# A change to a kernel

A Trainium2 kernel in Tile for eight cores. Each change is traced through the code before it is run; then its result is given, and at the end why.

## The inputs

From the reference program:

~~~python
kernel_name = 'mk_seq_postln_d1_jaxref_r4_942cfd'
~~~

The reference program's inputs, by name, type and shape, before any split over the cores:

~~~text
L0_attn_x: bfloat16 [4, 2048, 256]
L0_attn_sin: bfloat16 [1369, 16]
L0_attn_cos: bfloat16 [1369, 16]
L0_attn_w_qkv: bfloat16 [256, 768]
L0_attn_b_qkv: bfloat16 [768]
L0_attn_w_proj: bfloat16 [256, 256]
L0_attn_b_proj: bfloat16 [256]
L0_ffn_w_gate: bfloat16 [704, 256]
L0_ffn_w_up: bfloat16 [704, 256]
L0_ffn_w_down: bfloat16 [256, 704]
~~~

## The kernel

This version passes the check below.

~~~python
import concourse.bass as bass
import concourse.tile as tile
from concourse import mybir
from concourse.masks import make_identity
F32 = mybir.dt.float32
BF16 = mybir.dt.bfloat16
I32 = mybir.dt.int32
ALU = mybir.AluOpType
ACTF = mybir.ActivationFunctionType
AX = mybir.AxisListType
N_TOK, C, H, DH = 2048, 256, 16, 16
N_ROPE = 1369
PREFIX = N_TOK - N_ROPE
OWN = N_TOK // 2
INTER = 704
GROUP = [list(range(8))]
ALL = ("core_a", "core_b", "hbm")
def input_shard_spec():
    return {
        "L0_attn_x": (("core_a", "core_b"), None, None),
        "L0_ffn_w_gate": (ALL, None),
        "L0_ffn_w_up": (ALL, None),
        "L0_ffn_w_down": (ALL, None),
    }
def kernel(tc, ins, outs):
    nc = tc.nc
    x = ins["L0_attn_x"]
    cos, sin = ins["L0_attn_cos"], ins["L0_attn_sin"]
    w_qkv, b_qkv = ins["L0_attn_w_qkv"], ins["L0_attn_b_qkv"]
    w_proj, b_proj = ins["L0_attn_w_proj"], ins["L0_attn_b_proj"]
    w_gate, w_up, w_down = ins["L0_ffn_w_gate"], ins["L0_ffn_w_up"], ins["L0_ffn_w_down"]
    out = outs[0]
    V, S, G, T, SY = nc.vector, nc.scalar, nc.gpsimd, nc.tensor, nc.sync
    from contextlib import ExitStack
    with ExitStack() as es:
        pool = lambda **k: es.enter_context(tc.tile_pool(**k))
        cst = pool(name="cst", bufs=1)
        dram = pool(name="dram", bufs=1, space=bass.MemoryType.DRAM)
        wk = pool(name="wk", bufs=3)
        pP = pool(name="pP", bufs=16)
        psS = es.enter_context(tc.psum_pool(name="psS", bufs=3))
        psO = es.enter_context(tc.psum_pool(name="psO", bufs=1))
        psM = es.enter_context(tc.psum_pool(name="psM", bufs=1))
        pid = SY.partition_id()
        half = pid % 2
        vpid = V.partition_id()
        vhalf = vpid % 2
        es.enter_context(tc.manual_schedule())
        csn = cst.tile([128, 2, 16, DH], BF16, name="csn")
        p0, j0 = PREFIX // 16, PREFIX % 16
        for i in range(2):
            V.memset(csn[0 : p0 + 1, i], 1.0 - i)
        xn = cst.tile([128, 16, C], BF16, name="xn")
        xv = x[0, :, :].rearrange("(p j) c -> p j c", j=16)
        wqkv = cst.tile([128, 2, 3 * C], BF16, name="wqkv")
        wv_ = w_qkv[:, :].rearrange("(c p) n -> p c n", p=128)
        bqkv = cst.tile([1, 3 * C], BF16, name="bqkv")
        bv_bc = cst.tile([128, C], BF16, name="bv_bc")
        bp_bc = cst.tile([128, C], BF16, name="bp_bc")
        wp = cst.tile([128, 2, C], BF16, name="wp")
        wgu = cst.tile([88, 2, C], BF16, name="wgu")
        wd = cst.tile([32, INTER], BF16, name="wd")
        for i, src in ((0, cos), (1, sin)):
            S.dma_start(
                out=csn[p0 + 1 : 128, i],
                in_=src[16 - j0 : N_ROPE, :].rearrange("(p j) d -> p j d", j=16),
            )
        for i, src in ((0, cos), (1, sin)):
            S.dma_start(out=csn[p0 : p0 + 1, i, j0:16, :], in_=src[0 : 16 - j0, :].unsqueeze(0))
        S.dma_start(out=wqkv[:, :, 0 : 2 * C], in_=wv_[:, :, 0 : 2 * C])
        for q in range(4):
            hf = half if q < 2 else (1 - half)
            SY.dma_start(
                out=xn[:, q * 4 : q * 4 + 4, :],
                in_=xv[:, bass.ds(hf * 8 + (q % 2) * 4, 4), :],
            )
            if q == 0:
                SY.dma_start(out=bqkv[:], in_=b_qkv[:].unsqueeze(0))
        S.dma_start(out=wqkv[:, :, 2 * C : 3 * C], in_=wv_[:, :, 2 * C : 3 * C])
        SY.dma_start(out=bv_bc[:], in_=b_qkv[2 * C : 3 * C].partition_broadcast(128))
        SY.dma_start(out=bp_bc[:], in_=b_proj[:].partition_broadcast(128))
        SY.dma_start(out=wp[:], in_=w_proj[:, :].rearrange("(c p) n -> p c n", p=128))
        SY.dma_start(out=wgu[:, 0, :], in_=w_gate[:, :])
        SY.dma_start(out=wgu[:, 1, :], in_=w_up[:, :])
        SY.dma_start(out=wd[:], in_=w_down[:, :])
        ident = cst.tile([128, 128], BF16, name="ident")
        make_identity(nc, ident[:])
        identf = cst.tile([128, 128], F32, name="identf")
        one1 = cst.tile([1, 1], BF16, name="one1")
        G.memset(one1[:], 1.0)
        warm = cst.tile([1, 1], F32, name="warm")
        S.activation(warm[:], one1[:], ACTF.Exp)
        mhalf = cst.tile([128, 8], F32, name="mhalf")
        xT = [cst.tile([128, 2, 512], BF16, name=f"xT{i}") for i in range(4)]
        Tt = [cst.tile([128, 512], BF16, name=f"Tt{i}") for i in range(4)]
        KT = [[cst.tile([128, 512], BF16, name=f"KT{h}_{i}") for i in range(4)] for h in range(4)]
        QT = [[cst.tile([128, 512], BF16, name=f"QT{h}_{i}") for i in range(2)] for h in range(4)]
        vA = [cst.tile([128, 4, H, 32], BF16, name=f"vA{i}") for i in range(4)]
        tn = [cst.tile([128, 4, 4, 2, DH], BF16, name=f"tn{i}") for i in range(4)]
        bx = cst.tile([128, 8, C], F32, name="bx")
        bias_row = cst.tile([1, 2, H, 32], BF16, name="bias_row")
        wQK = [cst.tile([128, 2, H, 32], BF16, name=f"wqk{i}") for i in range(2)]
        bqk = cst.tile([128, 8], F32, name="bqk")
        def spread(eng, dst, src):
            eng.tensor_copy(dst[..., 0:16], src)
            eng.tensor_scalar(out=dst[..., 16:24], in0=src[..., 8:16], scalar1=-1.0, scalar2=0.0, op0=ALU.mult, op1=ALU.add)
            eng.tensor_copy(dst[..., 24:32], src[..., 0:8])
        for i in range(2):
            b_ = bqkv[:, i * C : (i + 1) * C].rearrange("p (h d) -> p h d", d=DH)
            d_ = bias_row[:, i]
            G.tensor_copy(d_[:, :, 0:16], b_)
            G.tensor_scalar(out=d_[:, :, 16:24], in0=b_[:, :, 8:16], scalar1=-1.0, scalar2=0.0, op0=ALU.mult, op1=ALU.add)
            G.tensor_copy(d_[:, :, 24:32], b_[:, :, 0:8])
        G.tensor_copy(identf[:], ident[:])
        G.memset(mhalf[:], -0.5)
        for k in range(4):
            G.memset(vA[k][:, :, :, 16:32], 0.0)
            G.memset(vA[k][:, :, :, 16:17], 1.0)
        def w_prep(i, hs):
            for c in range(2):
                src = wqkv[:, c, i * C : (i + 1) * C].rearrange("p (h d) -> p h d", d=DH)[:, hs]
                d_ = wQK[i][:, c, hs]
                V.tensor_copy(d_[:, :, 0:16], src)
                V.tensor_scalar(out=d_[:, :, 16:24], in0=src[:, :, 8:16], scalar1=-1.0, scalar2=None, op0=ALU.mult)
                V.tensor_copy(d_[:, :, 24:32], src[:, :, 0:8])
        dup = cst.tile([128, 4, 2, DH], BF16, name="dup")
        idv = ident[:].rearrange("p (g e d) -> p g e d", g=4, e=2)
        for e in range(2):
            V.tensor_tensor(out=dup[:, :, e, :], in0=idv[:, :, 0, :], in1=idv[:, :, 1, :], op=ALU.add)
        def psum(slot, shape, dt, name):
            if slot == "S":
                return psS.tile(shape, dt, name=name, tag="S")
            return psM.tile(shape, dt, name=name, tag="M")
        def tn_build(pc):
            hf = vhalf if pc < 2 else (1 - vhalf)
            for i in range(2):
                V.tensor_copy(
                    tn[pc][:, :, :, i, :],
                    csn[:, i, bass.ds(hf * 8 + (pc % 2) * 4, 4), :].unsqueeze(2).to_broadcast([128, 4, 4, DH]),
                )
        def do_T(pc, eng, slot="S"):
            ps = psum(slot, [128, 4, 128], BF16, "tps")
            for j in range(4):
                T.transpose(ps[:, j, :], tn[pc][:, j].rearrange("p g i d -> p (g i d)"), ident[:])
            f = S.copy if eng == "S" else V.tensor_copy
            f(Tt[pc][:], ps[:].rearrange("p j t -> p (j t)"))
        def do_xT(pc, eng, slot="S"):
            ps = psum(slot, [128, 2, 4, 128], BF16, "xps")
            for j in range(4):
                for c in range(2):
                    T.transpose(ps[:, c, j, :], xn[:, pc * 4 + j, c * 128 : c * 128 + 128], ident[:])
            f = S.copy if eng == "S" else V.tensor_copy
            f(xT[pc][:], ps[:].rearrange("p c j t -> p c (j t)"))
        def qk_mm(i, hg, pc, slot):
            ps = psum(slot, [128, 512], F32, "qkps")
            for c in range(2):
                T.matmul(
                    ps[:], lhsT=wQK[i][:, c, hg * 4 : hg * 4 + 4, :].rearrange("p h e -> p (h e)"),
                    rhs=xT[pc][:, c, :], start=(c == 0), stop=(c == 1),
                )
            return ps
        def do_K(hg, pc, slot="M"):
            k_evac(hg, pc, qk_mm(1, hg, pc, slot))
        def k_evac(hg, pc, ps):
            V.scalar_tensor_tensor(
                out=KT[hg][pc][:], in0=ps[:], scalar=bqk[:, 4 + hg : 5 + hg], in1=Tt[pc][:], op0=ALU.add, op1=ALU.mult
            )
        def gen_Q(hg, pc, slot="M", eng="V"):
            yield ("M", 0)
            ps = qk_mm(0, hg, pc, slot)
            yield ("E", us(512))
            qq = wk.tile([128, 512], BF16, name="qq", tag="qq")
            V.scalar_tensor_tensor(
                out=qq[:], in0=ps[:], scalar=bqk[:, hg : hg + 1], in1=Tt[pc][:], op0=ALU.add, op1=ALU.mult
            )
            yield ("M", 0)
            ps2 = psum(slot, [128, 512], F32, "qdps")
            T.matmul(ps2[:], lhsT=dup[:].rearrange("p g e d -> p (g e d)"), rhs=qq[:], start=True, stop=True)
            yield ("E", us(512))
            (S.copy if eng == "S" else V.tensor_copy)(QT[hg][pc][:], ps2[:])
        def do_TX(pc):
            ps0 = psM.tile([128, 512], BF16, name="tps", tag="M")
            ps1 = psO.tile([128, 1024], BF16, name="xps", tag="O")
            for j in range(4):
                T.transpose(ps0[:, j * 128 : j * 128 + 128], tn[pc][:, j].rearrange("p g i d -> p (g i d)"), ident[:])
            for j in range(4):
                for c in range(2):
                    o = (c * 4 + j) * 128
                    T.transpose(ps1[:, o : o + 128], xn[:, pc * 4 + j, c * 128 : c * 128 + 128], ident[:])
            V.tensor_copy(Tt[pc][:], ps0[:])
            V.tensor_copy(xT[pc][:], ps1[:].rearrange("p (c t) -> p c t", c=2))
        def do_V4(pc):
            ps = psS.tile([128, 4, C], F32, name="vps", tag="S")
            for j in range(4):
                for c in range(2):
                    T.matmul(
                        ps[:, j], lhsT=xT[pc][:, c, j * 128 : j * 128 + 128],
                        rhs=wqkv[:, c, 2 * C : 3 * C], start=(c == 0), stop=(c == 1),
                    )
            V.tensor_tensor(
                out=vA[pc][:, :, :, 0:16], in0=ps[:].rearrange("p j (h d) -> p j h d", d=DH),
                in1=bv_bc[:].rearrange("p (h d) -> p h d", d=DH).unsqueeze(1).to_broadcast([128, 4, H, DH]), op=ALU.add,
            )
        us = lambda n: (70 + n) / 960.0
        def gen_quant(src, dst, P, nb, tg, half_scale=False, over=False):
            n = nb * 16
            yield ("D", us(n) + 0.4)
            am = wk.tile([P, nb], F32, name="am" + tg, tag="am" + tg)
            sc = wk.tile([P, nb], F32, name="sc" + tg, tag="sc" + tg)
            rc = wk.tile([P, nb], F32, name="rc" + tg, tag="rc" + tg)
            v = src if over else wk.tile([P, nb, 16], F32, name="v" + tg, tag="v" + tg)[:]
            m = wk.tile([P, nb, 16], F32, name="m" + tg, tag="m" + tg)
            bc = lambda t: t[:].unsqueeze(2).to_broadcast([P, nb, 16])
            V.tensor_reduce(out=am[:], in_=src, axis=AX.X, op=ALU.max, apply_absolute_value=True)
            V.tensor_scalar(out=sc[:], in0=am[:], scalar1=(1.0 / 6.0) * (1 + 4e-7), scalar2=1e-12, op0=ALU.mult, op1=ALU.max)
            V.reciprocal(rc[:], sc[:])
            yield ("D", us(n))
            V.tensor_tensor(out=v, in0=src, in1=bc(rc), op=ALU.mult)
            yield ("D", us(n / 2))
            V.tensor_scalar(out=m[:].bitcast(I32), in0=v.bitcast(I32), scalar1=0x7F800000, scalar2=None, op0=ALU.bitwise_and)
            yield ("D", us(n / 2))
            V.tensor_scalar(out=m[:], in0=m[:], scalar1=1.0, scalar2=1.5 * 2.0**22, op0=ALU.max, op1=ALU.mult)
            yield ("D", us(n))
            V.tensor_tensor(out=v, in0=v, in1=m[:], op=ALU.add)
            yield ("D", us(n))
            V.tensor_tensor(out=v, in0=v, in1=m[:], op=ALU.subtract)
            yield ("D", us(n))
            V.scalar_tensor_tensor(out=dst, in0=v, scalar=0.5 if half_scale else 1.0, in1=bc(sc), op0=ALU.mult, op1=ALU.mult)
        blk = lambda ap: ap.rearrange("p (b e) -> p b e", e=16)
        mine = cst.tile([128, 544], BF16, name="mine")
        every = cst.tile([128, 8, 544], BF16, name="every")
        DB = [(0, 128), (128, 256), (256, 352), (352, 480), (480, 608), (608, 704)]
        def gen_weights():
            gq = cst.tile([88, 2, C], BF16, name="gq")
            dq = cst.tile([32, INTER], BF16, name="dq")
            for i in range(2):
                yield from gen_quant(blk(wgu[:, i, :]), blk(gq[:, i, :]), 88, 16, "x", half_scale=(i == 1))
            wdf = wk.tile([32, INTER], F32, name="h", tag="h")
            G.tensor_copy(wdf[:], wd[:])
            yield from gen_quant(blk(wdf[:]), blk(dq[:]), 32, 44, "h", over=True)
            yield ("M", 0)
            ps = psM.tile([128, 544], BF16, name="wps", tag="M")
            for i in range(2):
                for c in range(2):
                    T.transpose(ps[:, (i * 2 + c) * 88 : (i * 2 + c + 1) * 88], gq[:, i, c * 128 : c * 128 + 128], ident[0:88, 0:88])
            for c, (a, b) in enumerate(DB):
                T.transpose(ps[0 : b - a, 352 + c * 32 : 384 + c * 32], dq[:, a:b], ident[0:32, 0:32])
            yield ("E", 1.2)
            V.memset(mine[96:128, :], 0.0)
            V.tensor_copy(mine[:, 0:352], ps[:, 0:352])
            for c, (a, b) in enumerate(DB):
                V.tensor_copy(mine[0 : b - a, 352 + c * 32 : 384 + c * 32], ps[0 : b - a, 352 + c * 32 : 384 + c * 32])
            with tc.collective(replica_groups=GROUP, shared_outs=[every[:]], sems=1) as cc:
                (recv,) = cc.sems
                cc.remote_dma_broadcast_einops(every[:], mine[:], remote_sem=recv, repeat="R p f -> S p R f")
                cc.wait_inc(recv, 16, acquire=[every[:]])
        CH = [(0, 256), (256, 256), (512, 128), (640, 128), (768, 128), (896, 128)]
        order = [(0, 0), (1, 0), (0, 1), (0, 2), (0, 3), (1, 1), (1, 2), (1, 3)] + [(ci, hg) for ci in (2, 3, 4, 5) for hg in range(4)]
        steps = []
        for n, (ci, hg) in enumerate(order):
            q0, Q = CH[ci]
            KS = 512 // Q
            for ktg in range(16 // KS):
                for pr in range(2):
                    steps.append((ci, q0, Q, hg, ktg * KS, KS, pr))
        NP = len(steps) // 2
        rsum = cst.tile([128, OWN // 128, H], F32, name="rsum")
        sts, Ps, ops, onat = {}, {}, {}, {}
        def emit_S(i):
            if i >= len(steps):
                return
            ci, q0, Q, hg, kt0, KS, pr = steps[i]
            for b in act + list(bg):
                if isinstance(b, Bg) and b.next and b.key in ((hg, "K"), (hg, "Q", q0 // 512)):
                    flush_m()
                    b.run()
            s = psS.tile([128, 2, 512], F32, name="sT", tag="S")
            qc = q0 % 512
            for k in range(KS):
                for gi in range(2):
                    r = 32 * (2 * pr + gi)
                    kt = kt0 + k
                    T.matmul(
                        s[:, gi, k * Q : (k + 1) * Q],
                        lhsT=KT[hg][kt // 4][r : r + 32, (kt % 4) * 128 : (kt % 4) * 128 + 128],
                        rhs=QT[hg][q0 // 512][r : r + 32, qc : qc + Q], start=True, stop=True,
                    )
            sts[i] = s
        def emit_E(i):
            p = pP.tile([128, 2, 512], BF16, name="pT", tag="P")
            S.activation(p[:], sts.pop(i)[:], ACTF.Exp, scale=0.25)
            Ps[i] = p
        def emit_PV(g):
            ci, q0, Q, hg, kt0, KS, _ = steps[2 * g]
            if kt0 == 0:
                if "oT" not in ops:
                    ops["oT"] = psO.tile([128, 2, 256], F32, name="oT", tag="O")
                ops[ci, hg] = ops["oT"][:, order.index((ci, hg)) % 2]
            o = ops[ci, hg]
            for k in range(KS):
                for pr in range(2):
                    p = Ps[2 * g + pr]
                    for gi in range(2):
                        h4 = 2 * pr + gi
                        kt = kt0 + k
                        T.matmul(
                            o[32 * h4 : 32 * h4 + 32, 0:Q], lhsT=vA[kt // 4][:, kt % 4, hg * 4 + h4, :],
                            rhs=p[:, gi, k * Q : (k + 1) * Q], start=(kt == 0), stop=(kt == 15),
                        )
            del Ps[2 * g], Ps[2 * g + 1]
            return kt0 + KS == 16
        def mtile(shape, dt, name):
            if tail_mode:
                return psS.tile(shape, dt, name=name, tag="S")
            return psM.tile(shape, dt, name=name, tag="M")
        def gen_finish_hg(ci, hg):
            q0, Q = CH[ci]
            nt = Q // 128
            o = ops.pop((ci, hg))
            if hg == 0:
                onat[ci] = wk.tile([128, nt, C], BF16, name="onat", tag="onat", bufs=4)
            yield ("D", us(Q))
            osb = wk.tile([128, Q], F32, name="osb", tag="osb")
            V.tensor_copy(osb[:], o[:, 0:Q])
            yield ("M", 0)
            ps = mtile([128, nt, 4, 32], F32, "onps")
            for t in range(nt):
                T.transpose(ps[:, t].rearrange("p g e -> p (g e)"), osb[:, t * 128 : t * 128 + 128], identf[:])
            yield ("E", 0.5)
            rc = rsum[:, q0 // 128 : q0 // 128 + nt, hg * 4 : hg * 4 + 4]
            V.reciprocal(rc, ps[:, :, :, 16])
            V.tensor_tensor(
                out=onat[ci][:, :, hg * 64 : hg * 64 + 64].rearrange("p t (g d) -> p t g d", d=DH),
                in0=ps[:, :, :, 0:16], in1=rc.unsqueeze(3).to_broadcast([128, nt, 4, DH]), op=ALU.mult,
            )
        tail_mode = []
        obs, left = {}, {}
        def gen_ln(src, dst, tg):
            yield ("D", us(256) + 0.3)
            st6 = wk.tile([128, 6], F32, name="st6" + tg, tag="st6" + tg)
            mv = wk.tile([128, 2], F32, name="mv" + tg, tag="mv" + tg)
            rs = wk.tile([128, 1], F32, name="rs" + tg, tag="rs" + tg)
            V.bn_stats(st6[:], src)
            V.bn_aggr(mv[:], st6[:])
            V.tensor_scalar(out=rs[:], in0=mv[:, 1:2], scalar1=1e-5, scalar2=None, op0=ALU.add)
            G.tensor_tensor(out=rs[:], in0=rs[:], in1=mhalf[:, 0:1], op=ALU.pow)
            yield ("L", 0.9)
            yield ("D", us(256))
            V.tensor_scalar(out=dst, in0=src, scalar1=mv[:, 0:1], scalar2=rs[:], op0=ALU.subtract, op1=ALU.mult)
        def send_out(ci):
            q0, Q = CH[ci]
            nt, j = Q // 128, q0 // 128
            every_o = wk.tile([128, 8, nt, C], BF16, name="every_o", tag="every_o", bufs=1)
            with tc.collective(replica_groups=GROUP, shared_outs=[every_o[:]], sems=1) as cc:
                (recv,) = cc.sems
                cc.remote_dma_broadcast_einops(
                    every_o[:].rearrange("p r t c -> p r (t c)"), obs[ci][:].rearrange("p t c -> p (t c)"),
                    remote_sem=recv, repeat="R p f -> S p R f",
                )
                cc.wait_inc(recv, 16, acquire=[every_o[:]])
            dst = out[:, :, :].rearrange("b (p h j) c -> p b h j c", h=2, p=128)
            last = ci == len(CH) - 1
            for r in range(8):
                e = S if last and r % 2 else SY
                e.dma_start(out=dst[:, r // 2, r % 2, j : j + nt, :], in_=every_o[:, r])
        def gen_ffn(ci, t, later, split=None):
            q0, Q = CH[ci]
            nt, j = Q // 128, q0 // 128 + t
            if t == 0:
                obs[ci] = wk.tile([128, nt, C], BF16, name="ob", tag="ob", bufs=3)
                left[ci] = nt
            yield ("M", 0)
            on = onat[ci]
            ps = mtile([128, 2, 128], BF16, "otps")
            for c in range(2):
                T.transpose(ps[:, c, :], on[:, t, c * 128 : c * 128 + 128], ident[:])
            yield ("E", us(128))
            oTb = wk.tile([128, 2, 128], BF16, name="oTb", tag="oTb")
            V.tensor_copy(oTb[:], ps[:])
            yield ("M", 0)
            yp = mtile([128, C], F32, "yp")
            for c in range(2):
                T.matmul(yp[:], lhsT=oTb[:, c, :], rhs=wp[:, c, :], start=(c == 0), stop=(c == 1))
            yield ("E", us(256))
            y = wk.tile([128, C], F32, name="y", tag="y")
            V.tensor_tensor(out=y[:], in0=yp[:], in1=bx[:, j, :], op=ALU.add)
            x1 = wk.tile([128, C], F32, name="x1", tag="x1")
            yield from gen_ln(y[:], x1[:], "a")
            xq = wk.tile([128, C], BF16, name="xq", tag="xq")
            yield from gen_quant(blk(x1[:]), blk(xq[:]), 128, 16, "x")
            yield ("M", 0)
            ps = mtile([128, 2, 128], BF16, "xqps")
            for c in range(2):
                T.transpose(ps[:, c, :], xq[:, c * 128 : c * 128 + 128], ident[:])
            yield ("E", us(128))
            xqT = wk.tile([128, 2, 128], BF16, name="xqT", tag="xqT")
            V.tensor_copy(xqT[:], ps[:])
            h = wk.tile([128, INTER], F32, name="h", tag="h")
            hq = wk.tile([128, INTER], BF16, name="hq", tag="hq")
            hqT = wk.tile([128, 6, 128], BF16, name="hqT", tag="hqT")
            if split is not None:
                y2 = psM.tile([128, C], F32, name="y2", tag="M")
                for s in range(2):
                    split(gen_half(s, xqT, h, hq, hqT, y2))
            for s in range(2 if split is None else 0):
                yield ("G", 2 * us(352))
                gu = psS.tile([128, 2, 512], F32, name="gu", tag="S")
                for i in range(2):
                    for c in range(2):
                        o = (i * 2 + c) * 88
                        T.matmul(
                            gu[:, i, 0:352], lhsT=xqT[:, c, :], rhs=every[:, 4 * s : 4 * s + 4, o : o + 88],
                            start=(c == 0), stop=(c == 1),
                        )
                def fin(gu=gu, s=s):
                    th = wk.tile([128, 352], F32, name="th", tag="th")
                    S.activation(th[:], gu[:, 0, 0:352], ACTF.Tanh, scale=0.5)
                    def rest():
                        V.scalar_tensor_tensor(
                            out=th[:], in0=th[:], scalar=1.0, in1=gu[:, 0, 0:352], op0=ALU.add, op1=ALU.mult
                        )
                        V.tensor_tensor(out=h[:, s * 352 : s * 352 + 352], in0=th[:], in1=gu[:, 1, 0:352], op=ALU.mult)
                    return rest
                later(fin)
            yield ("W", 0)
            if split is None:
                yield from gen_down(h, hq, hqT)
                yield ("M", 0)
                y2 = mtile([128, C], F32, "y2")
                for c in range(6):
                    mm_down(y2, hqT, c)
                yield ("E", us(256))
            else:
                yield ("D", us(256))
            z = wk.tile([128, C], F32, name="z", tag="y")
            V.tensor_tensor(out=z[:], in0=y2[:], in1=x1[:], op=ALU.add)
            yield from gen_ln(z[:], obs[ci][:, t], "b")
            left[ci] -= 1
            if left[ci] == 0:
                send_out(ci)
        def mm_down(y2, hqT, c):
            a, b = DB[c]
            T.matmul(
                y2[:].rearrange("p (r n) -> p r n", r=8), lhsT=hqT[0 : b - a, c, :],
                rhs=every[0 : b - a, :, 352 + c * 32 : 384 + c * 32], start=(c == 0), stop=(c == 5),
            )
        def gen_half(s, xqT, h, hq, hqT, y2):
            n = 352
            yield ("G", 0.9)
            gu = psS.tile([128, 2, 512], F32, name="gu", tag="S")
            for i in range(2):
                for c in range(2):
                    o = (i * 2 + c) * 88
                    T.matmul(
                        gu[:, i, 0:n], lhsT=xqT[:, c, :], rhs=every[:, 4 * s : 4 * s + 4, o : o + 88],
                        start=(c == 0), stop=(c == 1),
                    )
            yield ("A", 0.35)
            th = wk.tile([128, n], F32, name="th", tag="th")
            S.activation(th[:], gu[:, 0, 0:n], ACTF.Tanh, scale=0.5)
            yield ("D", us(n))
            V.scalar_tensor_tensor(out=th[:], in0=th[:], scalar=1.0, in1=gu[:, 0, 0:n], op0=ALU.add, op1=ALU.mult)
            yield ("R", us(n))
            hv = h[:, s * n : s * n + n]
            V.tensor_tensor(out=hv, in0=th[:], in1=gu[:, 1, 0:n], op=ALU.mult)
            hb = blk(hv)
            am = wk.tile([128, 22], F32, name="amt", tag="amt", bufs=2)
            rc = wk.tile([128, 22], F32, name="rct", tag="rct", bufs=2)
            m = wk.tile([128, n], F32, name="mt", tag="mt", bufs=2)
            bc = lambda t_: t_[:].unsqueeze(2).to_broadcast([128, 22, 16])
            yield ("D", us(n))
            V.tensor_reduce(out=am[:], in_=hb, axis=AX.X, op=ALU.max, apply_absolute_value=True)
            yield ("D", 0.09)
            V.tensor_scalar(out=am[:], in0=am[:], scalar1=(1.0 / 6.0) * (1 + 4e-7), scalar2=1e-12, op0=ALU.mult, op1=ALU.max)
            yield ("D", 0.2)
            V.reciprocal(rc[:], am[:])
            yield ("D", us(n))
            V.tensor_tensor(out=hb, in0=hb, in1=bc(rc), op=ALU.mult)
            yield ("A", 0.35)
            S.activation(m[:], hv, ACTF.Abs, scale=2.0**22)
            yield ("D", us(n))
            V.scalar_tensor_tensor(out=hv, in0=m[:], scalar=1.5 * 2.0**22, in1=hv, op0=ALU.max, op1=ALU.add)
            yield ("D", us(n))
            V.scalar_tensor_tensor(out=hv, in0=m[:], scalar=1.5 * 2.0**22, in1=hv, op0=ALU.max, op1=ALU.subtract)
            yield ("D", us(n))
            V.scalar_tensor_tensor(
                out=blk(hq[:, s * n : s * n + n]), in0=hb, scalar=-1.0, in1=bc(am), op0=ALU.mult, op1=ALU.mult
            )
            yield ("M", 0.35)
            ps = mtile([128, 3, 128], BF16, "hqps")
            for c in range(3):
                a, b = DB[3 * s + c]
                T.transpose(ps[0 : b - a, c, :], hq[:, a:b], ident[:])
            yield ("E", us(256))
            V.tensor_copy(hqT[:, 3 * s : 3 * s + 2, :], ps[:, 0:2, :])
            S.copy(hqT[0:96, 3 * s + 2, :], ps[0:96, 2, :])
            yield ("P", 0.65)
            for c in range(3):
                mm_down(y2, hqT, 3 * s + c)
        def gen_down(h, hq, hqT):
            yield from gen_quant(blk(h[:]), blk(hq[:]), 128, 44, "h", over=True)
            yield ("M", 0)
            ps = mtile([128, 6, 128], BF16, "hqps")
            for c, (a, b) in enumerate(DB):
                T.transpose(ps[0 : b - a, c, :], hq[:, a:b], ident[:])
            yield ("E", us(384))
            for c in (0, 3):
                V.tensor_copy(hqT[:, c : c + 2, :], ps[:, c : c + 2, :])
                V.tensor_copy(hqT[0:96, c + 2, :], ps[0:96, c + 2, :])
        from collections import deque
        clk = {"act": 0.0, "dve": 0.0, "m": 0.0}
        bg = deque()
        pri, act = [], []
        class Bg:
            def __init__(self, make, key=None):
                self.key = key
                self.wait = 0
                self.ready = 0.0
                self.after = None
                self.gen = make(self)
                self.step()
            def step(self):
                self.next = next(self.gen, None)
            def run(self):
                while self.next:
                    self.step()
        def flush_m(extra=()):
            for b in list(pri) + list(act) + list(extra):
                while b.next and b.next[0] == "E":
                    b.next = next(b.gen, None)
            clk["m"] = 0.0
        tn_build(0)
        def tx_half(e):
            ps0 = psM.tile([128, 256], BF16, name="tps", tag="M")
            ps = psS.tile([128, 512], BF16, name="xps", tag="S")
            for j in range(2):
                T.transpose(
                    ps0[:, j * 128 : j * 128 + 128], tn[0][:, 2 * e + j].rearrange("p g i d -> p (g i d)"), ident[:]
                )
            for j in range(2):
                for c in range(2):
                    o = (c * 2 + j) * 128
                    T.transpose(ps[:, o : o + 128], xn[:, 2 * e + j, c * 128 : c * 128 + 128], ident[:])
            S.copy(Tt[0][:, e * 256 : e * 256 + 256], ps0[:])
            V.tensor_copy(xT[0][:, :, e * 256 : e * 256 + 256], ps[:].rearrange("p (c t) -> p c t", c=2))
        def qk_half(i, e, ps):
            for c in range(2):
                T.matmul(
                    ps, lhsT=wQK[i][:, c, 0:4, :].rearrange("p h e -> p (h e)"),
                    rhs=xT[0][:, c, e * 256 : e * 256 + 256], start=(c == 0), stop=(c == 1),
                )
        def rope_half(i, e, ps):
            sl = slice(e * 256, e * 256 + 256)
            dst = KT[0][0][:, sl] if i else wk.tile([128, 512], BF16, name="qq", tag="qq")[:, 0:256]
            V.scalar_tensor_tensor(
                out=dst, in0=ps, scalar=bqk[:, 4 * i : 4 * i + 1], in1=Tt[0][:, sl], op0=ALU.add, op1=ALU.mult
            )
            return dst
        def dup_half(e, qq, f):
            ps = psM.tile([128, 256], F32, name="qdps", tag="M")
            T.matmul(ps[:], lhsT=dup[:].rearrange("p g e d -> p (g e d)"), rhs=qq, start=True, stop=True)
            f(QT[0][0][:, e * 256 : e * 256 + 256], ps[:])
        tx_half(0)
        w_prep(0, slice(0, 4))
        w_prep(1, slice(0, 4))
        bps = psO.tile([128, 8], F32, name="bps", tag="O")
        for i in range(2):
            for hg in range(4):
                T.matmul(
                    bps[:, i * 4 + hg : i * 4 + hg + 1],
                    lhsT=bias_row[:, i, hg * 4 : hg * 4 + 4, :].rearrange("p h e -> p (h e)"),
                    rhs=one1[:], start=True, stop=True,
                )
        V.tensor_copy(bqk[:], bps[:])
        ps = psS.tile([128, 2, 512], F32, name="qkh", tag="S")
        qk_half(0, 0, ps[:, 0, 0:256])
        qk_half(1, 0, ps[:, 1, 0:256])
        qq0 = rope_half(0, 0, ps[:, 0, 0:256])
        rope_half(1, 0, ps[:, 1, 0:256])
        tx_half(1)
        dup_half(0, qq0, S.copy)
        tn_build(1)
        emit_S(0)
        ps = psS.tile([128, 2, 512], F32, name="qkh", tag="S")
        qk_half(1, 1, ps[:, 0, 0:256])
        rope_half(1, 1, ps[:, 0, 0:256])
        emit_S(1)
        do_TX(1)
        emit_S(2)
        emit_S(3)
        do_K(0, 1, "M")
        tn_build(2)
        def more_weights():
            w_prep(0, slice(4, 16))
            w_prep(1, slice(4, 16))
        def second_q():
            ps = psM.tile([128, 256], F32, name="qkh2", tag="M")
            qk_half(0, 1, ps[:])
            dup_half(1, rope_half(0, 1, ps[:]), V.tensor_copy)
        early = {
            0: [(1.3, lambda: do_TX(2))],
            1: [(0.75, lambda: do_K(0, 2)), (1.0, lambda: tn_build(3))],
            2: [(1.3, lambda: do_TX(3))],
            3: [(0.75, lambda: do_K(0, 3))],
            5: [(1.2, lambda: do_V4(0))],
            4: [(1.3, lambda: (more_weights(), second_q()))],
            7: [(1.2, lambda: do_V4(1))],
            9: [(1.2, lambda: do_V4(2))],
            11: [(1.2, lambda: do_V4(3))],
        }
        def gen_K(hg):
            for pc in range(4):
                yield ("M", 0)
                ps = qk_mm(1, hg, pc, "M")
                yield ("E", us(512))
                k_evac(hg, pc, ps)
        def gen_misc():
            yield ("D", 0)
            for j in range(8):
                G.tensor_tensor(out=bx[:, j, :], in0=xn[:, j, :], in1=bp_bc[:], op=ALU.add)
        gperiod = 0
        todo_T = deque()
        def later_for(b):
            def later(fn):
                b.wait += 1
                def f():
                    rest = fn()
                    def r():
                        rest()
                        b.ready = clk["dve"] + 0.15
                        b.wait -= 1
                    return r
                todo_T.append((gperiod + 2, f))
            return later
        for hg in range(1, 4):
            bg.append(Bg(lambda b, hg=hg: gen_Q(hg, 0), (hg, "Q", 0)))
            bg.append(Bg(lambda b, hg=hg: gen_K(hg), (hg, "K")))
        bg.append(lambda b: gen_misc())
        bg.append(lambda b: gen_weights())
        for hg in range(4):
            bg.append(Bg(lambda b, hg=hg: gen_Q(hg, 1), (hg, "Q", 1)))
        def on_pv(g):
            ci, q0, Q, hg, _, _, _ = steps[2 * g]
            pri.append(Bg(lambda b: gen_finish_hg(ci, hg)))
            if hg == 3:
                for t in range(Q // 128):
                    bg.append((lambda b, t=t: gen_ffn(ci, t, later_for(b)), pri[-1]))
        LAG = 6
        pv_next = 0
        def spend(b, cost, at):
            clk["dve"] = max(clk["dve"], at) + cost
            b.ready = clk["dve"] + 0.13
        def pe_pieces(at, g, kinds, margin):
            g_used = 0
            for b in pri + act:
                while b.next and b.next[0] in kinds and b.ready + margin <= at:
                    if b.next[0] == "M":
                        if clk["m"] > at:
                            break
                        b.ready = at + 0.5
                        clk["m"] = 1e9
                    else:
                        if g_used or g + 2 >= NP:
                            break
                        g_used += 1
                    b.step()
            return g_used
        def background(g, now, end, lim):
            while len(act) < 3 and bg:
                e = bg[0]
                if isinstance(e, tuple):
                    if e[1].next:
                        break
                    e = e[0]
                bg.popleft()
                act.append(e if isinstance(e, Bg) else Bg(e))
            while True:
                at = max(clk["dve"], now)
                best = None
                for b in pri + act:
                    while b.next and (b.next[0] == "L" or b.next[0] == "W" and not b.wait):
                        b.ready += b.next[1]
                        b.step()
                    if b.next and b.next[0] in "DE" and (best is None or max(b.ready, at) < max(best.ready, at)):
                        best = b
                if best is None or at > lim or best.ready > at + 0.8:
                    break
                kind, cost = best.next
                spend(best, cost, max(at, best.ready))
                if kind == "E":
                    clk["m"] = best.ready
                best.step()
            pe_pieces(end, g, "MG", 0.2)
            pri[:] = [b for b in pri if b.next]
            act[:] = [b for b in act if b.next]
        for g in range(NP):
            gperiod = g
            last = g == NP - 1
            now = clk["act"]
            emit_E(2 * g)
            fins = []
            while todo_T and todo_T[0][0] <= g:
                fins.append(todo_T.popleft()[1]())
                clk["act"] += 0.344
            emit_E(2 * g + 1)
            end = clk["act"] = clk["act"] + 1.81
            if g:
                emit_S(2 * g + 3)
            if g >= 9:
                pe_pieces(now + 0.9, g, "M", 0.4)
            emit_S(2 * g + 4)
            lag = max(1, LAG - max(0, g - 13) // 2)
            while pv_next <= g - lag:
                if emit_PV(pv_next):
                    on_pv(pv_next)
                pv_next += 1
            for cost, fn in early.pop(g, []):
                flush_m()
                fn()
                clk["dve"] = max(clk["dve"], end) + cost
            if 9 <= g and not last:
                background(g, now, end, now + 0.9 if fins else end - 0.2)
            for fn in fins:
                clk["dve"] = max(clk["dve"], now + 1.5) + 2 * us(352)
                fn()
        while pv_next < NP:
            if emit_PV(pv_next):
                on_pv(pv_next)
            pv_next += 1
        while todo_T:
            todo_T.popleft()[1]()()
        def drain(pending):
            while any(b.next for b in pending):
                for b in pending:
                    if b.next:
                        if b.next[0] == "M":
                            flush_m(pending)
                        b.step()
                        while todo_T:
                            todo_T.popleft()[1]()()
        flag = cst.tile([128, 16], F32, name="flag")
        flags = cst.tile([128, 8, 16], F32, name="flags")
        fbit = cst.tile([1, 1], I32, name="fbit")
        ones = cst.tile([128, 128], F32, name="ones")
        def gen_flag():
            ok = wk.tile([128, OWN // 128 * H], F32, name="ok", tag="ok", bufs=1)
            ok2 = wk.tile([128, 1], F32, name="ok2", tag="ok2", bufs=1)
            r_ = rsum[:].rearrange("p t h -> p (t h)")
            yield ("D", 0.5)
            G.memset(ones[:], 1.0)
            V.tensor_scalar(out=ok[:], in0=r_, scalar1=1e-20, scalar2=None, op0=ALU.is_ge)
            V.scalar_tensor_tensor(out=ok[:], in0=r_, scalar=1e20, in1=ok[:], op0=ALU.is_le, op1=ALU.mult)
            V.tensor_reduce(out=ok2[:], in_=ok[:], axis=AX.X, op=ALU.min)
            V.tensor_scalar(out=ok2[:], in0=ok2[:], scalar1=-1.0, scalar2=1.0, op0=ALU.mult, op1=ALU.add)
            yield ("M", 0)
            ps = mtile([128, 1], F32, "fps")
            T.matmul(ps[:], lhsT=ones[:], rhs=ok2[:], start=True, stop=True)
            yield ("E", 0.2)
            V.tensor_copy(flag[:], ps[:].to_broadcast([128, 16]))
            with tc.collective(replica_groups=GROUP, shared_outs=[flags[:]], sems=1) as cc:
                (recv,) = cc.sems
                cc.remote_dma_broadcast_einops(flags[:], flag[:], remote_sem=recv, repeat="R p f -> S p R f")
                cc.wait_inc(recv, 16, acquire=[flags[:]])
            yield ("D", 0.2)
            fm = wk.tile([1, 1], F32, name="fm", tag="fm", bufs=1)
            V.tensor_reduce(out=fm[:], in_=flags[0:1].rearrange("p r f -> p (r f)"), axis=AX.X, op=ALU.max)
            V.tensor_scalar(out=fbit[:], in0=fm[:], scalar1=1.0, scalar2=0.0, op0=ALU.min, op1=ALU.max)
        def last_pieces(gens):
            tail_mode.append(True)
            eng = {"D": 0.0, "P": 0.0, "A": 0.0}
            on = {"D": "D", "E": "D", "R": "D", "M": "P", "G": "P", "P": "P", "A": "A", "W": "D", "L": "D"}
            held = set()
            for b in gens:
                b.ready = 0.0
            while any(b.next for b in gens):
                best = None
                for i, b in enumerate(gens):
                    if not b.next:
                        continue
                    kind, cost = b.next
                    if kind == "L":
                        b.ready += cost
                        b.step()
                        break
                    if kind == "W":
                        if b.wait:
                            continue
                        b.step()
                        break
                    if kind in "MG" and len(held) >= 3:
                        continue
                    if kind == "P" and b.after is not None and b.after.next:
                        continue
                    start = max(b.ready, eng[on[kind]])
                    if best is None or start < best[0] - 1e-9:
                        best = (start, b, kind, cost)
                else:
                    start, b, kind, cost = best
                    if kind in "MG":
                        held.add(b)
                        cost = cost or 0.4
                    elif kind in "ER":
                        held.discard(b)
                    eng[on[kind]] = start + cost
                    b.ready = start + cost + (0.13 if on[kind] == "D" else 0.25)
                    b.step()
                    while todo_T:
                        rest = todo_T.popleft()[1]()
                        def fin(rest=rest, b=b):
                            yield ("R", 0.9)
                            rest()
                        f = Bg(lambda _: fin())
                        f.ready = b.ready + 0.5
                        held.discard(b)
                        held.add(f)
                        gens.append(f)
            tail_mode.clear()
        tail = []
        def split_for(b):
            def split(g):
                def counted():
                    yield from g
                    b.wait -= 1
                b.wait += 1
                k = Bg(lambda _: counted())
                k.ready = b.ready
                k.after = tail[-1] if b.wait == 2 else None
                tail.append(k)
            return split
        def start(e):
            return Bg(e[0] if isinstance(e, tuple) else e)
        flush_m()
        rest_ = act + [start(e) for e in list(bg)[:-1]]
        for b in pri:
            b.run()
        lt = Bg(lambda b: gen_ffn(len(CH) - 1, 0, later_for(b), split_for(b)))
        tail += [lt] + rest_ + [Bg(lambda b: gen_flag())]
        last_pieces(tail)
        redo = nc.values_load(fbit[0:1, 0:1], min_val=0, max_val=1)
        with tc.If(redo > 0):
            def scores(t, hd):
                hg, r = hd // 4, 32 * (hd % 4)
                halves = []
                for k2 in range(2):
                    s = psS.tile([128, 2, 512], F32, name="sN", tag="S")
                    for k in range(2):
                        T.matmul(
                            s[:, k], lhsT=QT[hg][t // 4][r : r + 32, (t % 4) * 128 : (t % 4) * 128 + 128],
                            rhs=KT[hg][2 * k2 + k][r : r + 32, :], start=True, stop=True,
                        )
                    halves.append(s)
                return halves
            for t in range(OWN // 128):
                for hd in range(H):
                    ss = scores(t, hd)
                    mx = wk.tile([128, 2], F32, name="mx", tag="mxs", bufs=1)
                    nm = wk.tile([128, 1], F32, name="nm", tag="nms", bufs=1)
                    for k2 in range(2):
                        V.tensor_reduce(
                            out=mx[:, k2 : k2 + 1], in_=ss[k2][:].rearrange("p a b -> p (a b)"), axis=AX.X, op=ALU.max
                        )
                    V.tensor_reduce(out=nm[:], in_=mx[:], axis=AX.X, op=ALU.max)
                    V.tensor_scalar(out=nm[:], in0=nm[:], scalar1=-0.25, scalar2=None, op0=ALU.mult)
                    o = ops["oT"][:, 0, 0:32]
                    for k2 in range(2):
                        p = pP.tile([128, 8, 128], BF16, name="pN", tag="P")
                        S.activation(p[:].rearrange("p a b -> p (a b)"), ss[k2][:].rearrange("p a b -> p (a b)"), ACTF.Exp, bias=nm[:], scale=0.25)
                        ps = psM.tile([128, 8, 128], BF16, name="ptps", tag="M")
                        for k in range(8):
                            T.transpose(ps[:, k], p[:, k], ident[:])
                        pt = pP.tile([128, 8, 128], BF16, name="pTs", tag="P")
                        V.tensor_copy(pt[:], ps[:])
                        for k in range(8):
                            kt = 8 * k2 + k
                            T.matmul(
                                o, lhsT=pt[:, k], rhs=vA[kt // 4][:, kt % 4, hd, :], start=(kt == 0), stop=(kt == 15)
                            )
                    V.reciprocal(nm[:], o[:, 16:17])
                    V.tensor_scalar(
                        out=xT[t // 4][:].rearrange("p c f -> p (c f)").rearrange("p (t c) -> p t c", c=C)[:, t % 4, hd * DH : hd * DH + DH],
                        in0=o[:, 0:16], scalar1=nm[:], scalar2=None, op0=ALU.mult,
                    )
            for ci, (q0, Q) in enumerate(CH):
                for t in range(Q // 128):
                    onat[ci] = xT[q0 // 512][:].rearrange("p c f -> p (c f)").rearrange("p (t c) -> p t c", c=C)[:, q0 % 512 // 128 :, :]
                    drain([Bg(lambda b: gen_ffn(ci, t, later_for(b)))])
~~~

## The check

Each version is built for the chip and then run in the instruction-level simulator with its race detector on. The run must end, and the outputs must be finite and agree with the reference within bounds. A version can fail by a data race, a semaphore race, a deadlock, NaN or inf, wrong values, a read of memory that it has not written, or a refusal by the build. The simulator fills memory that was never written with NaN and refuses most reads of bytes that still belong to an earlier tile. Tile gives a tile its slot at its first write; tiles of one tag take their slots in the order in which the code first writes them, while other ready work may be reordered; a deadlock over slots is found when the kernel is built.

## Change 1, to the kernel above

~~~diff
--- before.py
+++ after.py
@@ -266,7 +266,7 @@
         NP = len(steps) // 2
         rsum = cst.tile([128, OWN // 128, H], F32, name="rsum")
         sts, Ps, ops, onat = {}, {}, {}, {}
-        def emit_S(i):
+        def emit_S(i, defer=False):
             if i >= len(steps):
                 return
             ci, q0, Q, hg, kt0, KS, pr = steps[i]
@@ -275,17 +275,30 @@
                     flush_m()
                     b.run()
             s = psS.tile([128, 2, 512], F32, name="sT", tag="S")
+            sts[i] = s
             qc = q0 % 512
+            mms = []
             for k in range(KS):
                 for gi in range(2):
                     r = 32 * (2 * pr + gi)
                     kt = kt0 + k
-                    T.matmul(
+                    mms.append(lambda gi=gi, k=k, r=r, kt=kt: T.matmul(
                         s[:, gi, k * Q : (k + 1) * Q],
                         lhsT=KT[hg][kt // 4][r : r + 32, (kt % 4) * 128 : (kt % 4) * 128 + 128],
                         rhs=QT[hg][q0 // 512][r : r + 32, qc : qc + Q], start=True, stop=True,
-                    )
-            sts[i] = s
+                    ))
+            if defer:
+                return mms
+            for f in mms:
+                f()
+        def emit_pair(i):
+            a = emit_S(i, True) or []
+            b = emit_S(i + 1, True) or []
+            while a or b:
+                for l in (a, b):
+                    for f in l[:2]:
+                        f()
+                    del l[:2]
         def emit_E(i):
             p = pP.tile([128, 2, 512], BF16, name="pT", tag="P")
             S.activation(p[:], sts.pop(i)[:], ACTF.Exp, scale=0.25)
@@ -704,11 +717,14 @@
                 clk["act"] += 0.344
             emit_E(2 * g + 1)
             end = clk["act"] = clk["act"] + 1.81
-            if g:
-                emit_S(2 * g + 3)
-            if g >= 9:
-                pe_pieces(now + 0.9, g, "M", 0.4)
-            emit_S(2 * g + 4)
+            if g < 10 or todo_T or fins:
+                if g:
+                    emit_S(2 * g + 3)
+                if g >= 9:
+                    pe_pieces(now + 0.9, g, "M", 0.4)
+                emit_S(2 * g + 4)
+            else:
+                emit_pair(2 * g + 3)
             lag = max(1, LAG - max(0, g - 13) // 2)
             while pv_next <= g - lag:
                 if emit_PV(pv_next):
~~~

### Trace

1. Hunks in the diff's order.
- `emit_S(i, defer=False)`: new parameter.
- `sts[i] = s` moves ahead of the writes, and the matmuls become lambdas in `mms`. The buffers are unchanged: psS tag "S", [128,2,512] F32, 4 KiB per partition, two banks.
- `emit_pair(i)`: builds the lists of steps i and i+1, then issues two of the first, two of the second, alternately.
- Main loop: for g >= 10 with `todo_T` and `fins` both empty, `emit_pair(2 * g + 3)` replaces the two `emit_S` calls and drops the middle `pe_pieces(now + 0.9, g, "M", 0.4)`.

2. Do the closures see the right values? `gi`, `k`, `r`, `kt` are bound as lambda defaults. `s`, `hg`, `q0`, `Q`, `qc` belong to one `emit_S` call and do not change after it. Each list therefore writes its own tile with its own operands. The early `sts[i] = s` is read only by `emit_E(i)`: the nearest, step 2g+3, is popped in period g+1, after `emit_pair` has run both lists empty.

3. Does the loop end, and with every matmul issued? In `while a or b`, each pass runs `l[:2]` and deletes it. For Q=256, KS=2 and a list has 4 calls; for Q=128, KS=4 and it has 8. At the change of chunk one list has 4 and the other 8; the short one becomes empty and the slices do nothing. Steps: 8 groups of 16 and 16 groups of 8 give 256, NP=128. At g=126 the pair is 255 and 256; the second returns None and `or []` covers it. At g=127 both are None. No step is skipped: old and new branches each emit 2g+3 and 2g+4, so switching between them leaves no gap.

4. Can interleaving put two row tiles in one bank? Odd steps have pr=1, even ones pr=0. In a pair, a uses r=64 and 96, and b uses r=0 and 32. `s[:, gi, ...]` gives each gi one 2 KiB bank, so four row tiles go to four banks. Within one bank r is constant over k. The Trainium skill's PSUM page says different row tiles must not write one bank at the same time; here they never share one. Each matmul has `start=True, stop=True`, so clearing the bits of a bank loses no partial sum: no group adds up over several matmuls, and k writes disjoint columns.

5. Slots of "S", three of them. Typical g=20: tile 42 is waiting for its exp, 40 and 41 have just been read by `emit_E`. The pair is 43 and 44. First writes come in the order 43, 44, as before. 43 can take 40's slot and 44 can take 41's. The second two matmuls of 43 now stand behind the first two of 44 on the PE queue. Can that wait close a cycle? 44 waits for E(41), which needs S(41), already issued. No cycle.

6. The shifted case: `do_V4` at g=9 and g=11 takes an "S" tile after the score tiles. At g=11 the order is 25, 26, vps; at g=12 the pair is 27, 28. If slots rotate, vps follows 24, 27 follows 25, 28 follows 26. E(26) is issued only at g=13. The rest of 27 then stands behind E(26). E(26) needs S(26), complete in program order before the pair, and is ahead of E(27) on the Scalar queue. So PE waits for ACT, and ACT waits for nothing behind the blocked PE instruction. If instead vps's slot is handed over as freed, the wait is only for its VectorE evacuation, issued at g=11. Either way it ends.

7. The `gu` tiles also use tag "S". A "G" piece is issued in `background`, after the period's scores, and `later` queues `(gperiod + 2, f)` in `todo_T`. The guard `g < 10 or todo_T or fins` keeps the old order until the period that takes the fin, inclusive, because `fins` is then filled. `fn()` at that period's end issues the last reads of `gu`. The next pair can only follow a `gu` whose readers are already issued. Those VectorE readers wait for PE work ahead of the pair, so no circle forms.

8. Does a helper run between the two deferred lists do harm? The second `emit_S` may call `flush_m()` and `b.run()` for a K or Q generator. It happens after a's `tile()` call but before a's first write; the slot is taken at the write. These generators use `psM` ("M") and not psS. Their K or Q writes are issued before either list, so the first read of `KT[hg]` or `QT[hg]` follows its writer. `flush_m` advances only "E" pieces and stops at "G", so no `gu` slips in.

9. The dropped middle `pe_pieces`. It only advances "M" pieces; `background` still calls `pe_pieces(end, g, "MG", 0.2)`. Is anything needed on time from it? K and Q are forced in `emit_S`. The `psM` rule (one "M" open, `clk["m"] = 1e9` until its "E") is unchanged. The other risk is delay: 18 K and Q pieces, 8 of Q1, 1 of weights, 24 finishes and about 4 per ffn come to some 80 over about 118 periods.

10. Does delay reach a buffer limit? `onat` has 4 slots: chunk 4's first write comes after about g=98, chunk 0's ffns become ready at about g=41, behind weights and Q1, with over 50 periods to run. `ob` has 3 slots, also freed in chunk order. `x1` has 3 slots; `act` holds at most 3. At the tail, `rest_` takes what is left of `act` and `bg[:-1]`, plus the last ffn. Chunk 3 is ready near g=97, with some 30 periods for roughly 11 µs of DVE work plus waits; at 1.81 µs per period that leaves chunk 4 and the last one, within three. The exact clock positions are estimated here, not proved, and this is where doubt remains.

11. Last-period state: leftover "E" pieces are closed by `flush_m()` before the tail, and `pri` is run out. `psM` is thus free for `y2`. `bg[:-1]` still drops the final ffn: the last `on_pv` appends it in the closing PV loop, after the changed periods.

12. Weighing: no changed operand, bank or count shows a fault. The riskiest access is b's first write in `emit_pair` ahead of the rest of a; it closes through `emit_E` needing scores issued earlier. The residual risk is a slot deadlock from slower background work. The forecast is a pass.

Verdict before the run: it passes the check (chance of passing: 89 in 100).

### Result

The version passed the check.

## Why change 1 passed

A near version deadlocked:

~~~text
concourse.bass_interp.DeadlockException: Deadlock detected!
Tile sT_2852 (needed by I-2855, InstMatmult from kernel.py::285) is waiting for a slot of tag 'S' of pool 'psS' (bufs=3); all of that tag's slots are held by gu_2794, gu_2837, sT_2851.
If the tiles on a line above must be live at the same time, raise bufs= for their tag or give some of them another tag.
Core 0, ins I-2856, InstMatmult from kernel.py::285 deadlocked waiting for instruction I-2855, InstMatmult from kernel.py::285 to start in instruction I-2856
Core 0, ins I-2857, InstMatmult from kernel.py::285 deadlocked waiting for instruction I-2856, InstMatmult from kernel.py::285 to start in instruction I-2857
[cut]
~~~

From that version to this one:

~~~diff
--- before.py
+++ after.py
@@ -718,5 +718,5 @@
             emit_E(2 * g + 1)
             end = clk["act"] = clk["act"] + 1.81
-            if g < 10:
+            if g < 10 or todo_T or fins:
                 if g:
                     emit_S(2 * g + 3)
~~~

The weak place is `emit_pair`. Two matmuls of the first score tile are followed by two of the second, so the rest of the first stands behind the second's first write. That is safe only if the second tile can get a slot of the three in `psS` without the first one's exp.

In the near version, `if g < 10:` let pairs run while `gu` tiles were pending. Its message shows `gu_2794`, `gu_2837` and `sT_2851` holding every "S" slot while I-2855 needs one for `sT_2852`. `sT_2851` is freed only by its exp, which needs matmuls queued behind I-2855 (I-2857 is likely the first). The readers of the `gu` tiles come later in the code or likely wait behind that same work; the cut message does not show this.

Here `or todo_T or fins` keeps the whole-tile order. A `gu` written in period p has its `later(fin)` in `todo_T` until p+2, where it moves to `fins`, and its last reads are issued at that period's end. A whole first tile can always run its exp and free its slot.

The deciding rule is the check's rule that a tile gets its slot at its first write, plus the matmuls' written order, which `tc.manual_schedule()` in this kernel keeps on every engine.

On a chip. No chip run of this version is shown, and a pass in the simulator leaves that open.

The trace in hindsight. Step 7 decided it: it traced `todo_T` and `fins` from the "G" piece to the last `gu` read, and the test of these two is exactly what the near version lacked. Step 5 named the other half, that the second part of one tile stands behind the other's first write.

Step 10 rested on an estimate of the clock, as it said; the pass settles the doubt about a slot deadlock from slower background work for this build. Its "roughly 11 µs of DVE work" is low: the code's own costs for one unsplit `gen_ffn`, with its two `rest()` calls, add up to about 13.1 µs, still far below 30 periods. Step 9 has a false count: "about 4 per ffn". An unsplit `gen_ffn` has five "M" pieces (`otps`, `yp`, `xqps`, `hqps`, `y2`), so seven of them give 35 and the total is 18 + 8 + 1 + 24 + 35 = 86, not "some 80". The conclusion does not depend on it.

To carry over. When matmuls of two tiles of one tag are interleaved, count the slots that other tiles of that tag hold at the second tile's first write. Check that the second can get a slot without the first tile being finished.
